# A change to a kernel

A Trainium2 kernel in raw Bass. Each change is traced through the code before it is run; then its result is given, and at the end why.

## The inputs

From the reference program:

~~~python
kernel_name = 'mk_seq_postln_d1_jaxref_r4_3f31a7'
_drawn_inputs = setup_inputs
def setup_inputs(seed: int=0):
    np.random.seed(seed)
    _w = jnp.asarray
    def _L0_attn_setup():
        import math
        import jax, jax.numpy as jnp
        import numpy as np
        NUM_HEADS = 32
        HIDDEN = 1024
        HEAD_DIM = HIDDEN // NUM_HEADS
        NEG_INF = -1e+30
        def _alibi_slopes(n: int) -> jnp.ndarray:
            cp2 = 2 ** math.floor(math.log2(n))
            base = 2.0 ** (-2.0 ** (-(math.log2(cp2) - 3)))
            slopes = base ** np.arange(1, cp2 + 1, dtype=np.float64)
            if cp2 != n:
                extra_base = 2.0 ** (-2.0 ** (-(math.log2(2 * cp2) - 3)))
                rem = min(cp2, n - cp2)
                extra = extra_base ** np.arange(1, 1 + 2 * rem, 2, dtype=np.float64)
                slopes = np.concatenate([slopes, extra])
            return jnp.asarray(slopes, dtype=jnp.float32)
        key = jax.random.key(seed)
        k1, k2, k3 = jax.random.split(key, 3)
        B, S = (2, 512)
        hidden_states = jax.random.normal(k1, (B, S, HIDDEN), dtype=jnp.float32)
        Wqkv = jax.random.normal(k2, (HIDDEN, NUM_HEADS * HEAD_DIM + 2 * HEAD_DIM), dtype=jnp.float32) * 0.02
        Wo = jax.random.normal(k3, (HIDDEN, HIDDEN), dtype=jnp.float32) * 0.02
        return {'hidden_states': hidden_states, 'Wqkv': Wqkv, 'Wo': Wo}
    _L0_attn_in = _L0_attn_setup()
    def _L0_ffn_setup():
        import jax, jax.numpy as jnp
        import numpy as np
        GROUP_SIZE = 128
        QMAX = 7.0
        QMIN = -8.0
        def quantize_dequantize(w):
            out_f, in_f = w.shape
            wg = w.reshape(out_f, in_f // GROUP_SIZE, GROUP_SIZE)
            absmax = jnp.max(jnp.abs(wg), axis=-1, keepdims=True)
            scale = absmax / QMAX
            safe_scale = jnp.where(scale > 0, scale, 1.0)
            q = jnp.clip(jnp.round(wg / safe_scale), QMIN, QMAX)
            wq = q * scale
            return wq.reshape(out_f, in_f)
        key = jax.random.key(seed)
        k1, k2, k3 = jax.random.split(key, 3)
        B, S, D_IN, D_OUT = (4, 512, 1024, 1024)
        x = jax.random.normal(k1, (B, S, D_IN), dtype=jnp.float32)
        weight = jax.random.normal(k2, (D_OUT, D_IN), dtype=jnp.float32) * 0.02
        bias = jax.random.normal(k3, (D_OUT,), dtype=jnp.float32) * 0.02
        return {'x': x, 'weight': weight, 'bias': bias}
    _L0_ffn_in = _L0_ffn_setup()
    _d = {'L0_attn_hidden_states': _L0_attn_in['hidden_states'], 'L0_attn_Wqkv': _L0_attn_in['Wqkv'], 'L0_attn_Wo': _L0_attn_in['Wo'], 'L0_ffn_weight': _L0_ffn_in['weight'], 'L0_ffn_bias': _L0_ffn_in['bias']}
    _x0 = _d['L0_attn_hidden_states']
    _d['L0_attn_hidden_states'] = jax.random.normal(jax.random.fold_in(jax.random.key(seed), 1), (4, 1024, 1024), dtype=_x0.dtype)
    del _x0
    return _d
def setup_inputs(seed=0):
    import zlib
    import numpy as np
    out = dict(_drawn_inputs(seed))
    spreads = {}
    factors = {'L0_ffn_bias': 3.407}
    for name, (base, spread) in spreads.items():
        noise = np.random.default_rng([zlib.crc32(name.encode()), seed]).standard_normal(out[name].shape)
        drawn = base * np.exp(spread * noise) if base else spread * noise
        out[name] = jnp.asarray(drawn.astype(out[name].dtype))
    for name, factor in factors.items():
        out[name] = (out[name] * factor).astype(out[name].dtype)
    return out
~~~

## The kernel

This version passes the check below. Parts that the changes do not touch are left out, as marked.

~~~python
import concourse.bass as bass
from concourse import mybir
from contextlib import ExitStack
import numpy as np
P = 128
B, S, H = 4, 1024, 1024
NH, D = 32, 32
T = B * S
KT = H // P
HPG = P // D
NG = NH // HPG
CH = 512
NCH = T // CH
QKV = NH * D + 2 * D
# ... lines 15 to 17 left out
MASKED = -1e30
SPANS = 16
# ... lines 20 to 34 left out
    distance = np.where(rel <= 0, rel, MASKED).astype(np.float32)
# ... lines 36 to 39 left out
    slope = np.broadcast_to(sl[None, :], (P, NH)).astype(np.float32)
    return {"c_qscale": qscale, "c_distance": distance, "c_qrows": q_rows, "c_krows": k_rows,
            "c_ident": np.eye(P, dtype=np.float32), "c_slope": np.ascontiguousarray(slope)}
class Tally:
    def __init__(self, eng, name, first):
        self.eng, self.reg = eng, eng.alloc_register(name)
        eng.reg_mov(self.reg, first)
    def wait(self, sem, value, to_next):
        if isinstance(value, int):
            self.eng.wait_ge(sem, value)
        else:
            self.eng.wait_ge(sem, self.reg)
            self.eng.reg_add(self.reg, self.reg, to_next)
def raw(ap):
    return ap.bitcast(fp32)
def run_loop(eng, total, unroll, body):
    trips = (total - 1) // unroll
    with eng.Fori(0, trips) as i:
        for u in range(unroll):
            body(i * unroll + u, u, i)
    for t in range(trips * unroll, total):
        body(t, t % unroll, t // unroll)
def edge_loop(eng, total, body):
    for t in range(2):
        body(t, t, 0)
    with eng.Fori(1, total // 2 - 1) as i:
        for u in range(2):
            body(i * 2 + u, u, i)
    for t in range(total - 2, total):
        body(t, t % 2, t // 2)
# ... lines 70 to 72 left out
class Ring:
    def __init__(self, K, banks):
        self.K = K
        self.bank = [n % banks for n in range(K)]
        self.prev = []
        for n in range(K):
            before = [m for m in range(n) if self.bank[m] == self.bank[n]]
            last = [m - K for m in range(K) if self.bank[m] == self.bank[n]]
            self.prev.append(before[-1] if before else last[-1])
    def free(self, t, n):
        return t * self.K + (self.K + self.prev[n] + 1)
def layer(nc, x, wqkv, wo, wf, bias, qscale, distance, qrows, krows, ident_h, slope_h, out):
    def dram(name, shape, dt):
        return nc.dram_tensor(name, shape, dt, kind="Internal").ap()
    q_hi_d = dram("q_hi_d", [NG, P, T], fp32)
    q_lo_d = dram("q_lo_d", [NG, P, T], fp32)
    k_d = dram("k_d", [3 * D, T], fp32)
    v_d = dram("v_d", [P, T // P, D], fp32)
    att_d = dram("att_d", [NG, P, T], fp32)
    sums_d = dram("sums_d", [B * NG, HPG, S], fp32)
    recip_d = dram("recip_d", [B * NG, HPG, S], fp32)
    wo_d = dram("wo_d", [2, P, KT, H], fp32)
    wf_d = dram("wf_d", [2, P, KT, H], fp32)
    project(nc, x, wqkv, wo, wf, qscale, ident_h, q_hi_d, q_lo_d, k_d, v_d, wo_d, wf_d)
# ... lines 97 to 112 stand in the diff
    ctx = ExitStack()
    with ctx:
        def sb(name, shape, dt=fp32):
            return ctx.enter_context(nc.sbuf_tensor(name, shape, dt))
        def sem(name):
            return ctx.enter_context(nc.semaphore(name))
        wq_hi, wq_lo = sb("wq_hi", [P, KT, QKV], f32r), sb("wq_lo", [P, KT, QKV], f32r)
        x_in = sb("x_in", [P, SUB, H])
        xt_hi, xt_lo = sb("xt_hi", [P, 2, KT, CH], f32r), sb("xt_lo", [P, 2, KT, CH], f32r)
# ... lines 122 to 127 left out
        wo_hi, wo_lo = sb("wo_hi", [P, H], f32r), sb("wo_lo", [P, H], f32r)
        ident = sb("ident1", [P, P])
        qscale = sb("qscale", [P, NG])
        seven, credit = sb("seven", [P, KT]), sb("credit", [P, 6])
        top, low, absmax, scale, isz, safe, scale0, rest, inv, half_lo = (sb(f"quant{n}", [P, KT]) for n in range(10))
# ... lines 133 to 139 stand in the diff
        x_loaded = sem("x_loaded")
        tr_done, tr_hi, tr_free = sem("tr_done"), sem("tr_hi"), sem("tr_free")
        mm_done, mm_hi, mm_free = sem("mm_done"), sem("mm_hi"), sem("mm_free")
        q_stored = [sem(f"q_stored{n}") for n in range(2)]
        kv_stored, vt_ready = sem("kv_stored"), sem("vt_ready")
        w_loaded, wo_loaded = sem("w_loaded"), sem("wo_loaded")
# ... lines 146 to 212 left out
        def _(pe):
            def product(t, u, c):
                pe.wait_ge(mm_free, mm_ring.free(t, c))
                cols = slice(NH * D, QKV) if c == 0 else slice((c - 1) * P, c * P)
                o = mm_ps[mm_ring.bank[c]][0:cols.stop - cols.start, :]
                for k in range(KT):
                    for n, (w, xt) in enumerate(((wq_hi, xt_hi), (wq_hi, xt_lo), (wq_lo, xt_hi))):
# ... lines 220 to 244 stand in the diff
                        for s in range(SUB):
                            done = nc.tensor.transpose(bank[:, s * D:(s + 1) * D], vt[:, s * P:(s + 1) * P], ident[0:D, 0:D])
                        done.then_inc(tr_done, 1)
                    if c == 3 and not last:
                        pe.wait_ge(x_loaded, t * 16 + 32)
# ... lines 250 to 253 left out
                    if c == 7:
                        pe.wait_ge(quant_steps, t * QSTEPS + QSTEPS)
                        for h in range(2):
                            pe.wait_ge(tr_free, tr_freed(t, TR_W + h) - 1 - h if last else KT + tr_ring.free(t, TR_W + h))
                            bank = tr_ps[tr_ring.bank[TR_W + h]]
                            for j in range(4):
# ... lines 260 to 266 stand in the diff
            for k in range(KT):
                act.wait_ge(tr_done, k + 1)
                nc.scalar.copy(xt_hi[:, 0, k, :], tr_ps[k % 4][:, :]).then_inc(tr_hi, 1)
            for k in range(KT):
                act.wait_ge(wq_in[k % 4], 16 * (k // 4 + 1))
                nc.scalar.copy(wq_hi[:, k, :], stage[:, k % 4, :]).then_inc(wq_hi_done, 1)
            def body(t, u, i):
# ... lines 274 to 300 left out
        def _(dve):
# ... lines 302 to 367 left out
            def fake_quantized(t):
                step, steps = quantizer(t, SCALE_STEPS + 2 * QUOT_STEPS)
                bc = scale[:, :, None].to_broadcast([P, KT, P])
                step(nc.vector.tensor_scalar(q, q, ROUND, ROUND, ALU.add, ALU.subtract))
                step(nc.vector.tensor_scalar(q, q, QMAX, QMIN, ALU.min, ALU.max))
                step(nc.vector.tensor_tensor(q, q, bc, ALU.mult))
                step(nc.vector.tensor_tensor(q, q, w, ALU.subtract))
# ... lines 375 to 381 stand in the diff
                                        ALU.subtract).then_inc(wo_lo_done, 1)
                for c in range(MM):
                    dve.wait_ge(mm_hi, t * MM + c + 1)
                    bank = mm_ps[mm_ring.bank[c]]
                    if c == 0:
                        dve.wait_ge(kv_stored, t * 64 + CREDIT)
                        nc.vector.tensor_tensor(k_lo[:, :], bank[0:D, :], raw(k_hi[:, :]), ALU.subtract).then_inc(mm_free, 1)
                    else:
                        dve.wait_ge(q_stored[(c - 1) % 2], t * (32 * QC // 2) + 32 * ((c - 1) // 2) + CREDIT)
# ... lines 391 to 397 stand in the diff
                    if 3 <= c <= 6 and not last:
                        for k in (2 * (c - 3), 2 * (c - 3) + 1):
# ... lines 400 to 410 stand in the diff
                        for h in range(2):
                            dve.wait_ge(tr_hi, t * (KT + 2) + (KT + h + 1 + (0 if last else KT)))
# ... lines 413 to 421 stand in the diff
    BPH = CH // P
    KR = 3 * D + 4 + SPANS
    SLOTS = 3
    SCB, MXB = 3, 3
    pieces = [(0, h, qb, 0, (qb + 1) * P) for h in range(HPG) for qb in range(BPH)]
# ... lines 427 to 478 left out
    add_list = [(t, x) for t in range(ITS) for x in pool_steps(t) if x[0] == "add"]
# ... lines 480 to 488 left out
    order, at = [], 0
    for step in plan:
        order.append([])
        for kind in step:
            if kind == "M":
                order[-1].append((1, ("piece", at)))
                at += 1
            elif kind in ("T", "L"):
                order[-1].append((1, ("turn", 0)) if kind == "T" else (0, ("turn", 1)))
    first_maxima = [(0, x) for step in order for ahead, x in step if ahead] + [(0, ("turn", 1))]
    def maxima_of(t, n):
        return [(t + ahead, x) for ahead, x in order[n] if t + ahead < ITS and (t + ahead > 0)]
    mx_list = first_maxima + [x for t in range(ITS) for n in range(NU) for x in maxima_of(t, n)]
    mx_use = {x: n for n, x in enumerate(mx_list)}
    assert len(mx_use) == len(mx_list) == ITS * (len(pieces) + HALF)
    sc_ring = Ring(SC, SCB)
    PR = 6
    PUTS = 16 * 2
    LOADS = 16 * (3 * HALF + 2)
    DIAG = [n for n, (c, i) in enumerate(units) if i >= BPH * c]
    assert sorted(cuts) == DIAG
    ctx = ExitStack()
    with ctx:
        def sb(name, shape, dt=fp32):
            return ctx.enter_context(nc.sbuf_tensor(name, shape, dt))
        def sem(name):
            return ctx.enter_context(nc.semaphore(name))
        q3 = [None, sb("q3_1", [P, HALF, HPG, CH], f32r)[:, :, :, :], None]
        for n, at in ((0, 0), (2, KT // 2)):
            q3[n] = w3[2][:, at:at + KT // 2, :].rearrange("p (c a) (x q) -> p c (a x) q", c=HALF, q=CH)
        k3 = [sb(f"k3_{n}", [P, S], f32r) for n in range(SLOTS)]
        v = [sb(f"v_{n}", [P, QB, D]) for n in range(SLOTS)]
        probs = sb("probs", [P, PR, HPG, CH])
        distance = sb("distance", [P, S])
        ident = sb("ident2", [P, P])
        slope = sb("slope", [P, NH])
        ones = sb("ones", [P, D])
        credit = sb("credit2", [P, 6])
        unused = sb("unused", [P, MXB, CH], bf16)
        mx = sb("mx", [P, 3 * BPH * HPG])
        mx1 = sb("mx1", [P, BPH * HPG])
# ... lines 530 to 539 stand in the diff
        mx_done, mx_free = sem("mx_done"), sem("mx_free")
        mx1_done = sem("mx1_done")
# ... lines 542 to 560 stand in the diff
            for row, half in ((3 * D + 2, mxt_hi), (3 * D + 3, mxt_lo)):
                sp.dma_start(raw(q3[u][row:row + 1, c, :, :]).rearrange("r h q -> r (h q)"), raw(half[:, c, :])).then_inc(neg_max[u][c], 16)
        def put_att(sp, t, c):
            b, g = t // NG, t % NG
            sp.wait_ge(att_done, t * HALF + (c + 1) + CREDIT)
            sp.wait_ge(sums_done, t * HALF + (c + 1))
            sp.dma_start(att_d[bass.ds(g, 1), :, bass.ds(b * S + c * CH, CH)].rearrange("g p q -> p (g q)"), att[:, c, :]).then_inc(att_stored[c], 16)
# ... lines 568 to 583 stand in the diff
            put_max(sp, 0, 0, 1)
            def body(t, u, i):
                first, last, before_last = (isinstance(t, int) and t == n for n in (0, ITS - 1, ITS - 2))
                if not first:
                    put_max(sp, t, u, 1)
                    sp.wait_ge(pv_done, block_done["V", NU - 1, t - 1])
                if not last and not before_last:
                    load(sp, t + 2, (u + 2) % SLOTS)
                if first:
                    for w, src, arrived in zip(w3[:2], (wo_d[0], wo_d[1]), w3_in):
                        sp.dma_start(raw(w[:, :, :]), src).then_inc(arrived, 16)
                if last:
                    sp.dma_start(raw(w3[2][:, :, :]), wf_d[0]).then_inc(w3_in[2], 16)
                if not first:
                    put_att(sp, t - 1, 1)
                if last:
                    for c in range(HALF):
# ... lines 601 to 624 stand in the diff
                nc.gpsimd.affine_select(out=block_of, in_=block_of, compare_op=ALU.is_ge, fill=0.0, base=0,
                                        pattern=[[0, HPG], [1, P]], channel_multiplier=-1).then_inc(cut_done, 1)
            def add(t, source, to, h0, h1):
                pool.wait_ge(pv_done, block_done["V", to, t])
                pool.wait_ge(exp_done, t * EXPS + (EXPS + HPG * (source + 1)))
# ... lines 630 to 637 left out
            def body(t, u, i):
                for step in pool_steps(t):
                    if step[0] == "cut":
                        cut(t, step[1])
                    else:
                        add(t, *step[1:])
            every_step(ITS, SLOTS, body)
        @block.tensor
        def _(pe):
# ... lines 647 to 688 left out
            def total(t, n):
# ... lines 690 to 702 left out
                for h in range(HPG):
                    last = nc.tensor.matmul(sum_ps[h * D:(h + 1) * D, lo - c * CH:lo - c * CH + N], ones[:, :], probs[:, n % PR, h, 0:N],
                                            start=(n == mine[0]), stop=(n == mine[-1]))
                last.then_inc(pv_done, 1)
            def block_product(kind, n, t):
                if kind == "V":
# ... lines 709 to 717 stand in the diff
            def body(t, u, i):
                first, last = t == 0, t == ITS - 1
                nu = (u + 1) % SLOTS
                if not last:
                    pe.wait_ge(loaded[nu], (i + (2 if nu == 0 else 1)) * LOADS)
                for n in range(NU):
# ... lines 724 to 726 left out
                    for kind in plan[n]:
# ... lines 728 to 730 left out
                        elif kind[0] in "VO":
                            product = (kind[0], int(kind[1:].rstrip("-")), t - kind.count("-"))
                            if product in products and not late_in_last(product):
                                block_product(*product)
                        elif maxima and maxima[0][1][0] == ("piece" if kind == "M" else "turn"):
                            w, item = maxima.pop(0)
                            maxima_item(w, w % SLOTS, item)
                    assert not maxima
            every_step(ITS, SLOTS, body)
            for product in tail:
# ... lines 741 to 747 stand in the diff
                nc.scalar.copy(k3[n][3 * D:KR, :].rearrange("r (a q) -> r a q", a=2),
                               probs[3 * D:KR, 2, 0:2, :]).then_inc(rows_set, 1)
            act.wait_ge(rows_set, 2 * SLOTS)
# ... lines 751 to 754 left out
            def body(t, u, i):
                g = t % NG
                for n in range(NU):
                    _, N = span(units[n])
                    heads = heads_at_once(units[n])
                    old = t * NU + n - PR
                    if old >= 0:
                        ot, on = old // NU, old % NU
                        act.wait_ge(pv_done, max(block_done.get((kind, on, ot), 0) for kind in "VO"))
                        if (ot, on) in read_by_add:
                            act.wait_ge(add_done, read_by_add[ot, on])
                    for h in range(HPG):
                        use = scores_of[n] + h // heads
                        if h % heads == 0:
                            act.wait_ge(sc_done, t * SC + (use + 1))
                        at = (h % heads) * N
                        nc.scalar.activation(probs[:, n % PR, h, 0:N], sc_ps[sc_ring.bank[use]][:, at:at + N], ACT.Exp,
                                             scale=slope[:, bass.ds(g * HPG + h, 1)]).then_inc(exp_done, 1)
                    if n in sums_at and t >= sums_at[n][0]:
                        take_sums(t - sums_at[n][0], sums_at[n][1])
            every_step(ITS, SLOTS, body)
# ... lines 776 to 782 stand in the diff
                dve.wait_ge(mx_done, use + 1)
                bank = mx_ps[use % MXB]
                if kind == "piece":
                    _, h, qb, k0, keys = pieces[m]
                    d0 = S - P - qb * P + k0
# ... lines 788 to 809 left out
            def body(t, u, i):
                last = t == ITS - 1
                for n in range(NU):
                    for w, item in maxima_of(t, n):
                        reduce_item(w, item)
                    if n in evacuate_at and t >= evacuate_at[n][0]:
                        evacuate(t - evacuate_at[n][0], evacuate_at[n][1])
                    if last and n == BPH:
                        dve.wait_ge(sums_back, 16)
# ... lines 819 to 827 stand in the diff
    HV = H // CH
    LSTEPS = 8
    ctx = ExitStack()
    with ctx:
        def sb(name, shape, dt=fp32):
            return ctx.enter_context(nc.sbuf_tensor(name, shape, dt))
        def sem(name):
# ... lines 835 to 842 stand in the diff
        yb = sb("yb", [P, H])
        yt_hi, yt_lo = sb("yt_hi", [P, KT, P], f32r), sb("yt_lo", [P, KT, P], f32r)
        z = sb("z", [P, 2, H])
        bias, credit = sb("bias", [P, H]), sb("credit3", [P, 2])
        ident = sb("ident3", [P, P])
        stats = [sb(f"stats{n}", [P, HV, 6]) for n in range(2)]
        mv = [sb(f"mv{n}", [P, 2]) for n in range(2)]
# ... lines 850 to 857 stand in the diff
        yb_done, yt_turned, yt_hi_done, yt_lo_done = sem("yb_done"), sem("yt_turned"), sem("yt_hi_done"), sem("yt_lo_done")
        f_done, z_sum, stored = sem("f_done"), sem("z_sum"), [sem(f"stored{n}") for n in range(2)]
# ... lines 860 to 881 stand in the diff
                sp.wait_ge(ln_steps[1], t * LSTEPS + LSTEPS)
                sp.dma_start(out_v[:, bass.ds(t, 1), :], z[:, u:u + 1, :]).then_inc(stored[u], 16)
            edge_loop(sp, NT, body)
            store(NT - 2, 0)
# ... lines 886 to 889 left out
        def _(pe):
            def product(ps, done, lhs, rhs, h):
                for k in range(KT):
                    for n, (a, w) in enumerate(((lhs[0], rhs[0]), (lhs[0], rhs[1]), (lhs[1], rhs[0]))):
                        last = nc.tensor.matmul(ps[h][:, :], a[:, k, :], w[:, k, h * CH:(h + 1) * CH],
                                                start=(k == 0 and n == 0), stop=(k == KT - 1 and n == 2))
                last.then_inc(done, 1)
# ... lines 897 to 904 left out
            def turn(t, u):
                pe.wait_ge(ln_steps[0], t * LSTEPS + LSTEPS)
                pe.wait_ge(yt_lo_done, t * 2)
                for j in range(2):
                    for k in range(4):
# ... lines 910 to 916 stand in the diff
                first = isinstance(t, int) and t == 0
                pe.wait_ge(at_lo_done, t + 1)
# ... lines 919 to 924 stand in the diff
                if not first:
                    linear(t - 1, 1 - u)
            edge_loop(pe, NT, body)
            turn(NT - 1, (NT - 1) % 2)
            linear(NT - 1, (NT - 1) % 2)
        @block.scalar
        def _(act):
            def split_hi(t, u, first=False):
# ... lines 933 to 939 stand in the diff
            def turned_hi(t, first=False):
                if not first:
                    act.wait_ge(f_done, t * HV)
                for j in range(2):
                    act.wait_ge(yt_turned, t * 2 + (j + 1))
                    nc.scalar.copy(yt_hi[:, j * 4:j * 4 + 4, :], t_ps[j][:, :].rearrange("p (k q) -> p k q", q=P)).then_inc(yt_hi_done, 1)
            split_hi(0, 0, True)
            def body(t, u, i):
                first, second = (isinstance(t, int) and t == n for n in (0, 1))
                last = isinstance(t, int) and t == NT - 1
                if not first and not second:
                    root(t - 2, 1)
                if not first:
                    turned_hi(t - 1)
                if not last:
                    split_hi(t + 1, 1 - u, first)
                root(t, 0)
            edge_loop(act, NT, body)
            root(NT - 2, 1)
            turned_hi(NT - 1)
            root(NT - 1, 1)
        @block.gpsimd
# ... lines 962 to 968 stand in the diff
                nc.gpsimd.tensor_tensor(yb[:, :], y[:, u, :], bias[:, :], ALU.add).then_inc(yb_done, 1)
            def body(t, u, i):
                add_bias(t, u)
# ... lines 972 to 983 stand in the diff
                cols = slice(h * CH, (h + 1) * CH)
                dve.wait_ge(done, t * HV + (h + 1))
                nc.vector.tensor_tensor(to[:, u, cols], ps[h][:, :], other[:, cols], ALU.add).then_inc(sums, 1)
                dve.wait_ge(sums, t * HV + (h + 1))
# ... lines 988 to 1009 left out
            def turned_lo(t):
                if not (isinstance(t, int) and t == 0):
                    dve.wait_ge(f_done, t * HV)
                for j in range(2):
                    dve.wait_ge(yt_hi_done, t * 2 + (j + 1))
                    nc.vector.tensor_tensor(yt_lo[:, j * 4:j * 4 + 4, :], t_ps[j][:, :].rearrange("p (k q) -> p k q", q=P),
                                            raw(yt_hi[:, j * 4:j * 4 + 4, :]), ALU.subtract).then_inc(yt_lo_done, 1)
            def z_half(t, u, i, h):
                if h == 0:
                    dve.wait_ge(yb_done, t + 1)
# ... lines 1020 to 1027 stand in the diff
                if not first and not second:
                    z_half(t - 2, u, i - 1, 1)
                    norm(t - 2, u, 1)
                    dve.wait_ge(yt_turned, (t - 1) * 2)
# ... lines 1032 to 1044 stand in the diff
            edge_loop(dve, NT, body)
            z_half(NT - 2, 0, NT // 2 - 1, 1)
            norm(NT - 2, 0, 1)
            turned_lo(NT - 1)
# ... lines 1049 to 1069 left out
~~~

## The check

Each version is built for the chip and then run in the instruction-level simulator with its race detector on. The run must end, and the outputs must be finite and agree with the reference within bounds. A version can fail by a data race, a semaphore race, a deadlock, NaN or inf, wrong values, a read of memory that it has not written, or a refusal by the build. The simulator fills memory that was never written with NaN and refuses most reads of bytes that still belong to an earlier tile.

## Change 1, to the kernel above

~~~diff
--- before.py
+++ after.py
@@ -97,16 +97,21 @@
     with ExitStack() as ctx:
         w3 = [ctx.enter_context(nc.sbuf_tensor(n, [P, KT, H], f32r)) for n in ("fo_hi", "fo_lo", "ff_hi")]
         w3_in = [ctx.enter_context(nc.semaphore(n)) for n in ("fo_hi_in", "fo_lo_in", "ff_hi_in")]
+        at_first = ctx.enter_context(nc.sbuf_tensor("at_first", [P, KT, P], fp32))
+        recip_first = ctx.enter_context(nc.sbuf_tensor("recip_first", [P, KT, P], fp32))
+        late = ctx.enter_context(nc.sbuf_tensor("late", [P, P], fp32))
+        at_loaded = [ctx.enter_context(nc.semaphore(f"at_loaded{n}")) for n in range(2)]
+        late_in, recip_stored = (ctx.enter_context(nc.semaphore(n)) for n in ("late_in", "recip_stored"))
         attend(nc, distance, qrows, krows, ident_h, slope_h, q_hi_d, q_lo_d, k_d, v_d, att_d, sums_d, recip_d,
-               wo_d, wf_d, w3, w3_in)
-        finish(nc, x, bias, ident_h, att_d, recip_d, wf_d, w3, w3_in, out)
+               wo_d, wf_d, w3, w3_in, at_first, recip_first, at_loaded, late, late_in, recip_stored)
+        finish(nc, x, bias, ident_h, att_d, recip_d, wf_d, w3, w3_in, at_first, recip_first, at_loaded, late, late_in, recip_stored, out)
 def project(nc, x, wqkv, wo, wf, qscale_h, ident_h, q_hi_d, q_lo_d, k_d, v_d, wo_d, wf_d):
     x_v = x.rearrange("b s h -> (b s) h").rearrange("(c s p) h -> p c s h", p=P, s=CH // P)
     SUB = CH // P
     QC = NG
     MM = QC + 1
     TR = KT + 2 + 1
-    mm_ring, tr_ring = Ring(MM, 4), Ring(TR, 4)
+    mm_ring, tr_ring = Ring(MM, 3), Ring(TR, 4)
     TR_V, TR_X, TR_W = 0, 1, 1 + KT
     SCALE_STEPS, QUOT_STEPS = 12, 12
     QSTEPS = SCALE_STEPS + 2 * QUOT_STEPS + 5
@@ -133,7 +138,7 @@
         half_hi = sb("half_hi", [P, KT], f32r)
         quot_hi, quot_lo, part = sb("quot_hi", [P, KT // 2, P], f32r), sb("quot_lo", [P, KT // 2, P]), sb("part", [P, KT // 2, P])
         psum = [ctx.enter_context(nc.psum_tensor(f"ps{n}", [P, CH], fp32)) for n in range(8)]
-        mm_ps, tr_ps = psum[:4], psum[4:]
+        mm_ps, tr_ps = psum[:3], psum[4:]
         consts_in = sem("consts_in")
         wq_in = [sem(f"wq_in{n}") for n in range(4)]
         wq_hi_done, wq_lo_done = sem("wq_hi_done"), sem("wq_lo_done")
@@ -220,25 +225,39 @@
                         last = nc.tensor.matmul(o, w[:, k, cols], xt[:, u, k, :], start=(k == 0 and n == 0),
                                                 stop=(k == KT - 1 and n == 2))
                 last.then_inc(mm_done, 1)
+            def first_products():
+                for k in range(KT):
+                    pe.wait_ge(wq_lo_done, k + 1)
+                    for c in range(3):
+                        if k == 0:
+                            pe.wait_ge(mm_free, mm_ring.free(0, c))
+                        cols = slice(NH * D, QKV) if c == 0 else slice((c - 1) * P, c * P)
+                        o = mm_ps[mm_ring.bank[c]][0:cols.stop - cols.start, :]
+                        for n, (w, xt) in enumerate(((wq_hi, xt_hi), (wq_hi, xt_lo), (wq_lo, xt_hi))):
+                            last = nc.tensor.matmul(o, w[:, k, cols], xt[:, 0, k, :], start=(k == 0 and n == 0),
+                                                    stop=(k == KT - 1 and n == 2))
+                        if k == KT - 1:
+                            last.then_inc(mm_done, 1)
             def transpose_x(bank, k):
                 for s in range(SUB):
                     last = nc.tensor.transpose(bank[:, s * P:(s + 1) * P], x_in[:, s, k * P:(k + 1) * P], ident[:, :])
                 last.then_inc(tr_done, 1)
-            v_chunks = Tally(pe, "v_chunks", 1)
+            v_chunks = Tally(pe, "v_chunks", 3)
             pe.wait_ge(consts_in, 32)
             pe.wait_ge(x_loaded, 16)
             for k in range(KT):
                 if k >= 4:
                     pe.wait_ge(tr_free, TR + k - 3)
                 transpose_x(tr_ps[k % 4], k)
-            pe.wait_ge(wq_lo_done, KT)
             pe.wait_ge(tr_free, TR + KT)
-            def body(t, u, i):
-                last = isinstance(t, int) and t == NCH - 1
+            first_products()
+            def body(t, u, i):
+                first, last = isinstance(t, int) and t == 0, isinstance(t, int) and t == NCH - 1
                 pe.wait_ge(tr_free, t * TR + (KT + TR_X + KT))
                 for c in range(MM):
-                    product(t, u, c)
-                    if c == 1:
+                    if not (first and c < 3):
+                        product(t, u, c)
+                    if c == (3 if first else 1):
                         pe.wait_ge(tr_free, KT + tr_ring.free(t, TR_V))
                         v_chunks.wait(vt_ready, t + 1, 1)
                         bank = tr_ps[tr_ring.bank[TR_V]]
@@ -260,7 +279,7 @@
                                 i = h * 4 + j
                                 done = nc.tensor.transpose(bank[:, j * P:(j + 1) * P], stage[:, 2, i * P:(i + 1) * P], ident[:, :])
                             done.then_inc(tr_done, 1)
-            run_loop(pe, NCH, 2, body)
+            edge_loop(pe, NCH, body)
         @block.scalar
         def _(act):
             act.wait_ge(consts_in, 32)
@@ -375,7 +394,7 @@
                 step(nc.vector.tensor_tensor(r, w, q, ALU.add))
                 assert steps[0] == QSTEPS
             def body(t, u, i):
-                last = isinstance(t, int) and t == NCH - 1
+                first, last = isinstance(t, int) and t == 0, isinstance(t, int) and t == NCH - 1
                 dve.wait_ge(wo_hi_done, t + 1)
                 dve.wait_ge(wo_stored, t * 32 + CREDIT)
                 nc.vector.tensor_tensor(wo_lo[:, :], stage[:, WO_STAGE, 0:H], raw(wo_hi[:, :]),
@@ -391,7 +410,7 @@
                         nc.vector.scalar_tensor_tensor(out=q_lo[:, (c - 1) % 2, :], in0=bank[:, :], scalar=qscale[:, c - 1:c],
                                                        in1=raw(q_hi[:, (c - 1) % 2, :]),
                                                        op0=ALU.mult, op1=ALU.subtract).then_inc(mm_free, 1)
-                    if c == 1:
+                    if c == (3 if first else 1):
                         dve.wait_ge(tr_done, tr_uses(t, TR_V))
                         nc.vector.tensor_copy(v_sb[:, :, :], tr_ps[tr_ring.bank[TR_V]][:, 0:SUB * D]
                                               .rearrange("p (s d) -> p s d", d=D)).then_inc(tr_free, 1)
@@ -400,11 +419,12 @@
                             dve.wait_ge(tr_hi, t * (KT + 2) + (KT + k + 1))
                             nc.vector.tensor_tensor(xt_lo[:, 1 - u, k, :], tr_ps[tr_ring.bank[TR_X + k]][:, :],
                                                     raw(xt_hi[:, 1 - u, k, :]), ALU.subtract).then_inc(tr_free, 1)
-                    if c == 0:
+                    n = c - 2 if first else c
+                    if n == 0:
                         group_scales(t)
-                    if c <= 3:
-                        quotients(t, c // 2, c % 2 == 0)
-                    elif c == 4:
+                    if 0 <= n <= 3:
+                        quotients(t, n // 2, n % 2 == 0)
+                    elif n == 4:
                         fake_quantized(t)
                     if c == 7:
                         dve.wait_ge(wf_stored, t * 32 + CREDIT)
@@ -413,9 +433,9 @@
                             nc.vector.tensor_tensor(wf_lo[:, h * 4:h * 4 + 4, :],
                                                     tr_ps[tr_ring.bank[TR_W + h]][:, :].rearrange("p (j o) -> p j o", o=P),
                                                     raw(wf_hi[:, h * 4:h * 4 + 4, :]), ALU.subtract).then_inc(tr_free, 1)
-            run_loop(dve, NCH, 2, body)
+            edge_loop(dve, NCH, body)
 def attend(nc, distance_h, qrows_h, krows_h, ident_h, slope_h, q_hi_d, q_lo_d, k_d, v_d, att_d, sums_d, recip_d,
-           wo_d, wf_d, w3, w3_in):
+           wo_d, wf_d, w3, w3_in, at_first, recip_first, at_loaded, late, late_in, recip_stored):
     ITS = B * NG
     QB = S // P
     HALF = S // CH
@@ -530,10 +550,11 @@
         mxt_hi, mxt_lo = sb("mxt_hi", [BPH * HPG, HALF, P], f32r), sb("mxt_lo", [BPH * HPG, HALF, P], f32r)
         att, sums = sb("att", [P, HALF, CH]), sb("sums", [P, HALF, CH])
         EARLY = ITS - 4
-        early, late = sb("early", [EARLY * HPG, S]), sb("late", [P, P])
+        early = sb("early", [EARLY * HPG, S])
         psum = [ctx.enter_context(nc.psum_tensor(f"pa{n}", [P, CH], fp32)) for n in range(8)]
         sc_ps, mx_ps, out_ps, sum_ps = psum[:SCB], psum[SCB:SCB + MXB], psum[6], psum[7]
-        consts_in, rows_set, ones_set = sem("consts_in2"), sem("rows_set"), sem("ones_set")
+        first_in, distance_in, consts_in = sem("first_in"), sem("distance_in"), sem("consts_in2")
+        rows_set, ones_set = sem("rows_set"), sem("ones_set")
         loaded = [sem(f"loaded{n}") for n in range(SLOTS)]
         neg_max = [[sem(f"neg_max{n}{c}") for c in range(HALF)] for n in range(SLOTS)]
         sc_done = sem("sc_done")
@@ -542,19 +563,23 @@
         mxt_hi_done = sem("mxt_hi_done")
         exp_done, cut_done = sem("exp_done"), sem("cut_done")
         pv_done, att_done, sums_done, add_done = sem("pv_done"), sem("att_done"), sem("sums_done"), sem("add_done")
-        sums_back, recip_done, recip_stored = sem("sums_back"), sem("recip_done"), sem("recip_stored")
+        sums_back, recip_done = sem("sums_back"), sem("recip_done")
         att_stored = [sem(f"att_stored{c}") for c in range(HALF)]
         block = ctx.enter_context(nc.Block())
         def piece_cols(p):
             return p if p < 16 else 16 + (p - 16) // 2 + 16 * ((p - 16) % 2)
+        def load_queries(sp, t, u, c, arrived):
+            b, g = t // NG, t % NG
+            for row, half in ((0, q_hi_d), (D, q_hi_d), (2 * D, q_lo_d)):
+                src = half[g, :, b * S + c * CH:b * S + (c + 1) * CH].rearrange("(h d) q -> d h q", d=D)
+                sp.dma_start(raw(q3[u][row:row + D, c, :, :]), src).then_inc(arrived, 16)
+        def load_keys(sp, t, u, arrived):
+            sp.dma_start(raw(k3[u][0:3 * D, :]), k_d[:, bass.ds(t // NG * S, S)]).then_inc(arrived, 16)
         def load(sp, t, u):
-            b, g = t // NG, t % NG
-            tok = bass.ds(b * S, S)
-            for row, half in ((0, q_hi_d), (D, q_hi_d), (2 * D, q_lo_d)):
-                for c in range(HALF):
-                    src = half[g, :, b * S + c * CH:b * S + (c + 1) * CH].rearrange("(h d) q -> d h q", d=D)
-                    sp.dma_start(raw(q3[u][row:row + D, c, :, :]), src).then_inc(loaded[u], 16)
-            sp.dma_start(raw(k3[u][0:3 * D, :]), k_d[:, tok]).then_inc(loaded[u], 16)
+            b = t // NG
+            for c in range(HALF):
+                load_queries(sp, t, u, c, loaded[u])
+            load_keys(sp, t, u, loaded[u])
             sp.dma_start(v[u][:, :, :], v_d[:, bass.ds(b * QB, QB), :]).then_inc(loaded[u], 16)
         def put_max(sp, t, u, c):
             sp.wait_ge(mx_free, mx_use[t, ("turn", c)] + 1)
@@ -568,16 +593,14 @@
             sp.dma_start(sums_d[bass.ds(t, 1), :, c * CH:(c + 1) * CH].rearrange("t h q -> (t h) q"),
                          sums[0:P:D, c, :]).then_inc(att_stored[c], 16)
         early_d = [d[0:EARLY].rearrange("t h q -> (t h) q") for d in (sums_d, recip_d)]
-        late_d = [d[EARLY:ITS].rearrange("t h (a q) -> (t h a) q", q=P) for d in (sums_d, recip_d)]
+        late_d = sums_d[EARLY:ITS].rearrange("t h (a q) -> (t h a) q", q=P)
         @block.sync
         def _(sp):
-            load(sp, 0, 0)
-            sp.dma_start(distance[:, :], distance_h).then_inc(consts_in, 16)
-            sp.dma_start(ident[:, :], ident_h).then_inc(consts_in, 16)
-            for c in range(HALF):
-                sp.dma_start(probs[3 * D:KR, c, :, :], qrows_h[:, None, c * CH:(c + 1) * CH].to_broadcast([KR - 3 * D, HPG, CH])).then_inc(consts_in, 16)
-            sp.dma_start(probs[3 * D:KR, 2, 0:2, :], krows_h.rearrange("r (a q) -> r a q", a=2)).then_inc(consts_in, 16)
-            sp.dma_start(slope[:, :], slope_h).then_inc(consts_in, 16)
+            load_keys(sp, 0, 0, first_in)
+            load_queries(sp, 0, 0, 0, first_in)
+            sp.dma_start(distance[:, :], distance_h).then_inc(distance_in, 16)
+            load_queries(sp, 0, 0, 1, loaded[0])
+            sp.dma_start(v[0][:, :, :], v_d[:, bass.ds(0, QB), :]).then_inc(loaded[0], 16)
             load(sp, 1, 1)
             sp.wait_ge(rows_set, 2 * SLOTS)
             put_max(sp, 0, 0, 0)
@@ -601,24 +624,25 @@
                         sp.wait_ge(att_stored[c], EARLY * 32 + CREDIT)
                     sp.dma_start(early[:, :], early_d[0]).then_inc(sums_back, 16)
                 put_att(sp, t, 0)
+                if last:
+                    sp.wait_ge(recip_done, 1)
+                    sp.dma_start(early_d[1], early[:, :]).then_inc(recip_stored, 16)
+                    sp.wait_ge(recip_stored, 16)
+                    load_attended(sp, att_d, recip_d, at_first, recip_first, at_loaded[0], 0)
                 if not last:
                     put_max(sp, t + 1, (u + 1) % SLOTS, 0)
             every_step(ITS, SLOTS, body)
             put_att(sp, ITS - 1, 1)
             for c in range(HALF):
                 sp.wait_ge(att_stored[c], 32 * ITS + CREDIT)
-            sp.dma_start(late[:, :], late_d[0]).then_inc(sums_back, 16)
-            sp.wait_ge(recip_done, 1)
-            sp.dma_start(early_d[1], early[:, :]).then_inc(recip_stored, 16)
-            sp.wait_ge(recip_done, 2)
-            sp.dma_start(late_d[1], late[:, :]).then_inc(recip_stored, 16)
-            sp.wait_ge(recip_stored, 32)
+            sp.dma_start(late[:, :], late_d).then_inc(late_in, 16)
         @block.gpsimd
         def _(pool):
             for n, (count, first) in enumerate(((exp_done, EXPS), (att_done, CREDIT),
                                                 (att_stored[0], CREDIT), (att_stored[1], CREDIT))):
                 pool.memset(credit[:, n:n + 1], 0.0).then_inc(count, first)
             pool.memset(ones[:, :], 1.0).then_inc(ones_set, 1)
+            pool.memset(credit[:, 5:6], 0.0).then_inc(loaded[0], 16 * (3 + 1))
             def cut(t, n):
                 pool.wait_ge(exp_done, t * EXPS + (EXPS + HPG * (n + 1)))
                 block_of = probs[:, n % PR, :, 0:P]
@@ -709,9 +733,12 @@
                     values(t, t % SLOTS, n)
                 else:
                     total(t, n)
-            pe.wait_ge(consts_in, 16 * 6)
-            pe.wait_ge(loaded[0], LOADS)
+            pe.wait_ge(first_in, 16 * (3 + 1))
             for w, item in first_maxima:
+                if item == ("turn", 0):
+                    pe.wait_ge(consts_in, 16 * 5)
+                if item == ("piece", BPH * HPG):
+                    pe.wait_ge(loaded[0], LOADS)
                 maxima_item(0, 0, item)
             pe.wait_ge(rows_set, 2 * SLOTS)
             pe.wait_ge(ones_set, 1)
@@ -741,7 +768,12 @@
                 block_product(*product)
         @block.scalar
         def _(act):
-            act.wait_ge(consts_in, 16 * 6)
+            act.dma_start(ident[:, :], ident_h).then_inc(consts_in, 16)
+            for c in range(HALF):
+                act.dma_start(probs[3 * D:KR, c, :, :], qrows_h[:, None, c * CH:(c + 1) * CH].to_broadcast([KR - 3 * D, HPG, CH])).then_inc(consts_in, 16)
+            act.dma_start(probs[3 * D:KR, 2, 0:2, :], krows_h.rearrange("r (a q) -> r a q", a=2)).then_inc(consts_in, 16)
+            act.dma_start(slope[:, :], slope_h).then_inc(consts_in, 16)
+            act.wait_ge(consts_in, 16 * 5)
             for n in range(SLOTS):
                 nc.scalar.copy(q3[n][3 * D:KR, :, :, :].rearrange("r c h q -> r (c h q)"),
                                probs[3 * D:KR, 0:2, :, :].rearrange("r a b q -> r (a b q)")).then_inc(rows_set, 1)
@@ -776,7 +808,7 @@
             take_sums(ITS - 1, 1)
         @block.vector
         def _(dve):
-            dve.wait_ge(consts_in, 16 * 6)
+            dve.wait_ge(distance_in, 16)
             def reduce_item(w, item):
                 kind, m = item
                 use = mx_use[w, item]
@@ -819,9 +851,13 @@
                         nc.vector.reciprocal(early[:, :], early[:, :]).then_inc(recip_done, 1)
             every_step(ITS, SLOTS, body)
             evacuate(ITS - 1, 1)
-            dve.wait_ge(sums_back, 32)
-            nc.vector.reciprocal(late[:, :], late[:, :]).then_inc(recip_done, 1)
-def finish(nc, x, bias_h, ident_h, att_d, recip_d, wf_d, w3, w3_in, out):
+def load_attended(sp, att_d, recip_d, at_in, recip, loaded, t):
+    sp.dma_start(at_in[:, :, :], att_d[:, :, bass.ds(t * P, P)].rearrange("g p q -> p g q")).then_inc(loaded, 16)
+    b, at = t // (S // P), (t % (S // P)) * P
+    for h in range(HPG):
+        src = recip_d[bass.ds(b * NG, NG), h, bass.ds(at, P)]
+        sp.dma_start(recip[h * D:(h + 1) * D, :, :], src[None, :, :].to_broadcast([D, NG, P])).then_inc(loaded, 16)
+def finish(nc, x, bias_h, ident_h, att_d, recip_d, wf_d, w3, w3_in, at_first, recip_first, at_loaded, late, late_in, recip_stored, out):
     NT = T // P
     x_v = x.rearrange("b s h -> (b s) h").rearrange("(t p) h -> p t h", p=P)
     out_v = out.rearrange("b s h -> (b s) h").rearrange("(t p) h -> p t h", p=P)
@@ -835,8 +871,8 @@
             return ctx.enter_context(nc.semaphore(name))
         wo_hi, wo_lo, wf_hi = w3
         wf_lo = sb("ff_lo", [P, KT, H], f32r)
-        at_in = sb("at_in", [P, KT, P])
-        recip = sb("recip", [P, KT, P])
+        at_in = [at_first, sb("at_in", [P, KT, P])]
+        recip = [recip_first, sb("recip", [P, KT, P])]
         at_hi, at_lo = sb("at_hi", [P, 2, KT, P], f32r), sb("at_lo", [P, 2, KT, P], f32r)
         x_in = sb("x3_in", [P, 2, H])
         y = sb("y", [P, 2, H])
@@ -850,8 +886,8 @@
         var_eps, std, rstd0, ratio, fix, rstd = ([sb(f"ln{k}{n}", [P, 1]) for n in range(2)] for k in range(6))
         psum = [ctx.enter_context(nc.psum_tensor(f"pf{n}", [P, CH], fp32)) for n in range(6)]
         o_ps, f_ps, t_ps = psum[0:2], psum[2:4], psum[4:6]
-        consts_in, wf_lo_in, at_norm = sem("consts_in3"), sem("wf_lo_in"), sem("at_norm")
-        at_loaded, x_loaded = sem("at_loaded"), [sem(f"x3_loaded{n}") for n in range(2)]
+        ident_in, bias_in, wf_lo_in, at_norm = sem("ident_in3"), sem("bias_in"), sem("wf_lo_in"), sem("at_norm")
+        late_done, x_loaded = sem("late_done"), [sem(f"x3_loaded{n}") for n in range(2)]
         at_hi_done, at_lo_done = sem("at_hi_done"), sem("at_lo_done")
         o_done, y_sum, ln_steps = sem("o_done"), sem("y_sum"), [sem(f"ln_steps{n}") for n in range(2)]
         std_done = [sem(f"std_done{n}") for n in range(2)]
@@ -860,22 +896,27 @@
         block = ctx.enter_context(nc.Block())
         @block.sync
         def _(sp):
-            sp.dma_start(bias[:, :], bias_h[None, :].to_broadcast([P, H])).then_inc(consts_in, 16)
-            sp.dma_start(ident[:, :], ident_h).then_inc(consts_in, 16)
-            def load(t, u):
-                sp.dma_start(at_in[:, :, :], att_d[:, :, bass.ds(t * P, P)].rearrange("g p q -> p g q")).then_inc(at_loaded, 16)
-                b, at = t // (S // P), (t % (S // P)) * P
-                for h in range(HPG):
-                    src = recip_d[bass.ds(b * NG, NG), h, bass.ds(at, P)]
-                    sp.dma_start(recip[h * D:(h + 1) * D, :, :], src[None, :, :].to_broadcast([D, NG, P])).then_inc(at_loaded, 16)
+            def load_at(t, u):
+                load_attended(sp, att_d, recip_d, at_in[u], recip[u], at_loaded[u], t)
+            def load_x(t, u):
                 sp.dma_start(x_in[:, u:u + 1, :], x_v[:, bass.ds(t, 1), :]).then_inc(x_loaded[u], 16)
-            load(0, 0)
+            load_x(0, 0)
+            load_at(1, 1)
+            sp.dma_start(ident[:, :], ident_h).then_inc(ident_in, 16)
             sp.dma_start(raw(wf_lo[:, :, :]), wf_d[1]).then_inc(wf_lo_in, 16)
+            sp.dma_start(bias[:, :], bias_h[None, :].to_broadcast([P, H])).then_inc(bias_in, 16)
+            sp.wait_ge(late_done, 1)
+            sp.dma_start(recip_d[B * NG - 4:B * NG].rearrange("t h (a q) -> (t h a) q", q=P), late[:, :]).then_inc(recip_stored, 16)
             def body(t, u, i):
                 first, last = isinstance(t, int) and t == 0, isinstance(t, int) and t == NT - 1
+                before_last = isinstance(t, int) and t == NT - 2
                 if not last:
                     sp.wait_ge(at_lo_done, t + 1)
-                    load(t + 1, 1 - u)
+                    load_x(t + 1, 1 - u)
+                if not last and not before_last:
+                    load_at(t + 2, u)
+                if first:
+                    sp.wait_ge(recip_stored, 32)
                 if not first and not (isinstance(t, int) and t == 1):
                     store(t - 2, u)
             def store(t, u):
@@ -910,7 +951,6 @@
                         cols = slice((j * 4 + k) * P, (j * 4 + k + 1) * P)
                         last = nc.tensor.transpose(t_ps[j][:, k * P:(k + 1) * P], y[:, u, cols], ident[:, :])
                     last.then_inc(yt_turned, 1)
-            pe.wait_ge(consts_in, 32)
             pe.wait_ge(w3_in[0], 16)
             pe.wait_ge(w3_in[1], 16)
             def body(t, u, i):
@@ -919,6 +959,8 @@
                 pe.wait_ge(y_sum, t * HV)
                 at = (at_hi[:, u, :, :], at_lo[:, u, :, :])
                 product(o_ps, o_done, at, (wo_hi, wo_lo), 0)
+                if isinstance(t, int) and t == 1:
+                    pe.wait_ge(ident_in, 16)
                 if not first:
                     turn(t - 1, 1 - u)
                 product(o_ps, o_done, at, (wo_hi, wo_lo), 1)
@@ -933,7 +975,7 @@
                 act.wait_ge(at_norm, t + 1)
                 if not first:
                     act.wait_ge(o_done, (t - 1) * HV)
-                nc.scalar.copy(at_hi[:, u, :, :], at_in[:, :, :]).then_inc(at_hi_done, 1)
+                nc.scalar.copy(at_hi[:, u, :, :], at_in[u][:, :, :]).then_inc(at_hi_done, 1)
             def root(t, which):
                 act.wait_ge(ln_steps[which], t * LSTEPS + 3)
                 nc.scalar.activation(std[which][:, :], var_eps[which][:, :], ACT.Sqrt).then_inc(std_done[which], 1)
@@ -962,7 +1004,7 @@
         def _(pool):
             for u in range(2):
                 pool.memset(credit[:, u:u + 1], 0.0).then_inc(stored[u], CREDIT)
-            pool.wait_ge(consts_in, 32)
+            pool.wait_ge(bias_in, 16)
             def add_bias(t, u):
                 pool.wait_ge(ln_steps[0], t * LSTEPS + LSTEPS)
                 pool.wait_ge(z_sum, t * HV)
@@ -972,12 +1014,12 @@
             edge_loop(pool, NT, body)
         @block.vector
         def _(dve):
-            def normalize(t):
-                dve.wait_ge(at_loaded, (t + 1) * 16 * (1 + HPG))
-                nc.vector.tensor_tensor(at_in[:, :, :], at_in[:, :, :], recip[:, :, :], ALU.mult).then_inc(at_norm, 1)
+            def normalize(t, u, i):
+                dve.wait_ge(at_loaded[u], i * (16 * (1 + HPG)) + 16 * (1 + HPG))
+                nc.vector.tensor_tensor(at_in[u][:, :, :], at_in[u][:, :, :], recip[u][:, :, :], ALU.mult).then_inc(at_norm, 1)
             def split_lo(t, u):
                 dve.wait_ge(at_hi_done, t + 1)
-                nc.vector.tensor_tensor(at_lo[:, u, :, :], at_in[:, :, :], raw(at_hi[:, u, :, :]),
+                nc.vector.tensor_tensor(at_lo[:, u, :, :], at_in[u][:, :, :], raw(at_hi[:, u, :, :]),
                                         ALU.subtract).then_inc(at_lo_done, 1)
             def sum_and_stats(t, u, which, h):
                 done, ps, other, to, sums = ((o_done, o_ps, x_in[:, u, :], y, y_sum), (f_done, f_ps, yb, z, z_sum))[which]
@@ -1020,8 +1062,12 @@
                     dve.wait_ge(stored[u], i * 16 + CREDIT)
                 sum_and_stats(t, u, 1, h)
             stats_done = [Tally(dve, f"stats_done{n}", first * LSTEPS + 1) for n, first in enumerate((2, 0))]
-            normalize(0)
+            normalize(0, 0, 0)
             split_lo(0, 0)
+            normalize(1, 1, 0)
+            split_lo(1, 1)
+            dve.wait_ge(late_in, 16)
+            nc.vector.reciprocal(late[:, :], late[:, :]).then_inc(late_done, 1)
             def body(t, u, i):
                 first, second = (isinstance(t, int) and t == n for n in (0, 1))
                 last = isinstance(t, int) and t == NT - 1
@@ -1032,13 +1078,13 @@
                     dve.wait_ge(yb_done, t - 1)
                 dve.wait_ge(x_loaded[u], i * 16 + 16)
                 sum_and_stats(t, u, 0, 0)
-                if not last:
-                    normalize(t + 1)
+                if not first and not last:
+                    normalize(t + 1, 1 - u, i + u)
                 if not first:
                     turned_lo(t - 1)
                 sum_and_stats(t, u, 0, 1)
                 norm(t, u, 0)
-                if not last:
+                if not first and not last:
                     split_lo(t + 1, 1 - u)
                 if not first:
                     z_half(t - 1, 1 - u, i if u == 1 else i - 1, 0)
~~~

### Trace

1. Hunks in order.
- Top: `at_first`, `recip_first` (4096 B per partition each), `late` (512 B), `at_loaded[2]`, `late_in` and `recip_stored` move outside both phases. `mm_ring` becomes `Ring(MM, 3)`.
- `mm_ps` becomes `psum[:3]`.
- PE projection: `first_products`, Tally start 3, V transposes at c=3 for t=0, `edge_loop`.
- DVE projection: V copy at c=3 and quantizer pieces two products later for t=0, `edge_loop`.
- Attend: `late` leaves; `first_in` and `distance_in` split off; loads split; an early `load_attended`; `late_in`; pool credit on `loaded[0]`; constants issued on the ACT queue; new PE and DVE waits.
- Finish: double-buffered `at_in`/`recip`, `load_x` apart from `load_at`, split constant semaphores, `normalize(1)` and `split_lo(1)` moved before the loop, late reciprocal there.

2. Ring of 3, MM=9. `prev` for n=0,1,2 is 6-9=-3, -2, -1, so `free(0,n)` is 7, 8, 9. Four banks gave at most 9 for first uses, so the same initial credit suffices. `free(0,3)`=9+0+1=10, one real release (c=0, bank 0). `free(1,0)`=16, seven releases, c=0..6, and c=6 is the last user of bank 0. The ring holds.

3. `first_products`: three open groups, c=0,1,2. Are they in one bank? `mm_ring.bank` gives 0, 1, 2, so each `start` clears only its own bank's bits. Each k waits `wq_lo_done` k+1; `tr_free` TR+KT covers all `xt_lo`. The `mm_done` increments come in order c=0,1,2 at k=7, matching ACT's count. PE then skips c<3 at t=0.

4. `edge_loop`, NCH=8: t=0,1 static, i=1,2 gives 2..5, then 6,7. The Tally acts only for dynamic t: first t=2 needs `t + 1`=3, and it starts at 3. Later trips use 4, 5, 6. Any Tally in the DVE quantizer would need the same shift; those lines are left out.

5. t=0 V move: PE at c=3 does V before X, and DVE at c=3 copies V before its X pieces, so `tr_done` and `tr_free` numbering stays. Quantizer: n=c-2 puts scales at c=2, quotients at c=2..5, fake quantize at c=6. PE's c=7 wait on `quant_steps` needs DVE c=6, which needs nothing that PE issues after its own c=6 product and X transposes. No cycle in the printed lines. Where SP stores V relative to Q is left out.

6. Space in attend, bytes per partition: w3 98304, q3_1 16384, k3 12288, v 3072, probs 49152, distance 4096, ident 512, slope 128, ones 128, credit 24, unused 3072, mx and mx1 256, mxt 2048, att and sums 8192, early 4096, outer tiles 8704. The sum is 210456. The Trainium skill's SBUF page gives about 208 KiB usable, 212992. Finish comes to about 206000: w3 and wf_lo 131072, outer 8704, the second pair 8192, at_hi/lo 16384, x_in, y and z 24576, yb 4096, yt 8192, bias 4096, ident 512, small tiles. Both fit.

7. Attend start: `first_in` receives keys 16 + queries 48 = 64, the awaited `16 * (3 + 1)`. `loaded[0]` gets 48+16 by DMA plus 64 from the memset = 128 = LOADS, awaited before piece 16, the first of the second half. The next slot-0 load is `load(sp, 3, 0)` at t=1, behind `pv_done`. ACT's constants total 5×16=80, awaited by ACT and by PE at turn 0. DVE reads `distance` after `distance_in`. A plain DMA on the ACT queue is HWDGE and legal.

8. Early load: SP waits both `att_stored` at EARLY, then `recip_done` 1, stores `early`, and waits `recip_stored` 16. Tile 0 reads batch 0, rows 0..7 of 28 early rows. Its data and reciprocals are complete, and `at_loaded[0]` outlives the phase.

9. Late rows: `late` holds 4·4·8=128 rows of 128. DVE waits `late_in` 16, and SP stores after `late_done`. Could batch 3 be read too soon? SP waits `recip_stored` 32 in body 0; before it only tiles 0, 1, 2 were requested, all batch 0. That closes.

10. Double buffers. Body 0: `wait_ge(at_lo_done, 1)` then `load_at(2, 0)`. `split_lo(0)` followed normalize 0 and ACT's copy, so at_in[0] and recip[0] are free. Body 1 waits 2 and loads tile 3 into slot 1, also free. DVE counts: t+1=2 in body 1 uses slot 0, `i + u`=1, value 160, two loads of 80. t+1=3 in body 2 uses slot 1, i=1, value 160. Right. The ACT/DVE preamble has no cycle: `split_hi(1, 1, True)` needs only `at_norm` 2.

11. `x_in` shares that guard: `sp.wait_ge(at_lo_done, t + 1)` then `load_x(t + 1, 1 - u)`. What ties `at_lo_done` to x_in's reader? Formerly `split_lo(t)` ran in DVE body t-1 after both `sum_and_stats(t - 1, ..., 0, h)`, so the count t+1 meant x_in[1-u] had been read. Now `split_lo(1, 1)` stands before the loop. SP body 0: count 1, `load_x(1, 1)` into an unused slot, harmless. SP body 1: count 2 is reached in the preamble, then `load_x(2, 0)` writes x_in[:, 0]. Tile 0's x in that slot is read by DVE body 0, `sum_and_stats(t, u, 0, 0)` and `(…, 0, 1)`, after `o_done` 1 and 2.

12. Does another SP wait cover it? Between them are `late_done` 1 and `recip_stored` 32; `late_done` is incremented by the reciprocal before DVE body 0. Body 0 and body 1 of SP store nothing, as `store` is skipped for t=0 and 1. No wait on `y_sum`, `o_done` or `ln_steps` stands before `load_x(2, 0)`. The DMA write and the vector reads are unordered. Body 2 needs count 3, set by `split_lo(2)` in DVE body 1 after its sums, so only this load is exposed.

13. The same missing edge leaves `x_loaded[0]` weak: DVE's wait for 16 in body 0 is not ordered before the second load's increment. In practice load 0 lands long before, so the overwrite of x_in[0] is the more direct fault.

14. PE's constants: `ident_in` is awaited at t=1 before the first `turn`, and pool awaits `bias_in`. Both close.

15. Ranking: the unordered x_in[0] overwrite exists on every schedule and should be reported as a data race on SBUF; the semaphore weakness from the same edge comes second, and wrong values would follow only if the DMA wins. The hidden quantizer and store lines are not counted. Forecast: a data race in the last phase.

Verdict before the run: it fails with a data race (chance of passing: 5 in 100).

### Result

The version failed with a data race.

~~~text
RaceCondition: Single-core race (core 0)
WRITE(x3_in) without proper synchronization with prior op READ(x3_in) which is DVE instruction #3839, but this WRITE is only synchronized with DVE instructions through #3838. The current op is SDMA packets on HWDGE queue of SP (qSPDynamicHW) engines 0,1,2,3,4,5,6,7,8,9,10,11,12,13,14,15 (#766 on engine 0).
Prior Instruction I-23179 : DVE TensorTensor wait:S[o_done]>=1 out=[dt.float32@y_set:[[2048, 128], [1, 512]]] in=[dt.float32@pf0_set:[[512, 128], [1, 512]], dt.float32@x3_in_set:[[2048, 128], [1, 512]]] op=AluOpType.add  update:S[y_sum]++1
Current Instruction I-22157 :  SP DMACopy wait:S[at_lo_done]>=2 out=[dt.float32@x3_in_set:[[2048, 128], [1, 1024]]] in=[dt.float32@in_L0_attn_hidden_states_set+262144:[[1024, 128], [1, 1024]]] queue=qSPDynamicHW mode=Copy oob_is_err=True cce_op=AluOpType.bypass single_packet=False ant_dge_precooked=True  update:S[x3_loaded0]+=16
~~~

## Trying a fix

Steps 11 to 13 found this fault. I-22157 is `load_x(2, 0)` behind `at_lo_done` 2; I-23179, DVE #3839, is tile 0's first sum reading `x3_in`, one instruction beyond #3838. The load needs `y_sum` to reach `t * HV`, which also orders `x_loaded`.

~~~diff
--- before.py
+++ after.py
@@ -913,4 +913,6 @@
                 if not last:
                     sp.wait_ge(at_lo_done, t + 1)
+                    if not first:
+                        sp.wait_ge(y_sum, t * HV)
                     load_x(t + 1, 1 - u)
                 if not last and not before_last:
~~~

At t=1 the wait is for 2, both sums of tile 0, so its slot has been read and the next `x_loaded[0]` increment follows the vector wait. Those sums need only loads issued earlier, so no cycle arises; from t=2 the edge was already implied. Body 0 has no wait, because a wait for zero would count no increment. SBUF use is unchanged. The remaining risk is a later fault hidden by the stop, or the unprinted lines. Chance of passing: 88 in 100.

The patched version passed the check.

The run confirms that the added wait removes the reported race and that no later fault shows in the check; the patched version was not run on a chip. The patch cures the fault. It gives up the overlap of tile 2's x load with tile 0's sums, and `load_at(3, 1)`, whose own slot is free, also queues behind the wait. Placing `load_at(t + 2, u)` ahead of the added wait would avoid that, since `at_lo_done` already guards its slot; that order was not run.

## Why change 1 failed

The deciding rule is in the message and the code: a write must be ordered after the earlier read of the same bytes. In the passing kernel `split_lo(1, 1)` ran in DVE body 0 after both sums, and that protected the slot. The Trainium skill's overview states that engines synchronize only through semaphores, so on a chip tile 2's x could replace tile 0's before it is added (not run).

The trace in hindsight. The forecast was right. Step 11 decided it by asking what ties `at_lo_done` to x_in's reader, and step 12 excluded the other SP waits. The counts recompute: 210456 bytes, 160 for the second load of a slot, and `free(1,0)`=16.

Steps 2 to 5 lean on left-out credits, quantizer lines and V stores. The pass of the patched version, which keeps these parts, settles those doubts for the simulator. Step 13's "In practice load 0 lands long before" is a timing guess. The semaphore weakness it names is absent from the patched version, because the new wait in SP's second trip is met only after DVE has passed its first `x_loaded[0]` wait.

To carry over. When an instruction that increments a semaphore is moved ahead of other work on its engine, list every buffer whose reuse waits on that count. For each one, check that its last reader is still ordered before the reuse, by that increment or by another wait.
